# Early-fusion transformer layer with cosine attention and top-one expert feed-forward

A Trainium2 kernel in raw Bass, and a series of changes to it. Each change is traced through the code, then its result is given.

The kernel handles 128 batch items as 64 pairs of slots: each `period` runs the attention of one slot while it finishes the previous slot and prepares the next. Every engine follows the same step list from `period` and acts on the steps named in its own table; pairs 1 to 62 run in a hardware loop, the first and last are unrolled. Most kinds of tensor-engine result pass through three rotating PSUM banks, `job_banks`, filled under `job_done` and released under `job_read`, with a `Tally` counting jobs identically on the sync, vector and tensor engines. Scores go through `pair_ps`, exponentials through `probs`, and the probability-value product through `bank4` into `o_T`. Order between engines comes from semaphores; on the vector engine, `link` waits on `dve_chain` after dependent instructions.

## The inputs

The reference program's inputs, by name, type and shape:

~~~text
x: float32 [128, 3, 224, 224]
txt: float32 [128, 77, 192]
L0_tok_W: float32 [192, 768]
L0_tok_b: float32 [192]
L0_tok_pos: float32 [1, 196, 192]
L0_attn_theta: float32 [96]
L0_attn_W_combine: float32 [192, 96]
L0_ffn_router_w: float32 [192, 4]
L0_ffn_router_b: float32 [4]
L0_ffn_w1: float32 [4, 192, 192]
L0_ffn_b1: float32 [4, 192]
L0_ffn_w2: float32 [4, 192, 192]
L0_ffn_b2: float32 [4, 192]
~~~

## The kernel

This version passes the check below.

~~~python
import numpy as np
import concourse.bass as bass
from concourse import mybir
from contextlib import ExitStack
f32 = mybir.dt.float32
f16 = mybir.dt.float16
bf16 = mybir.dt.bfloat16
ALU = mybir.AluOpType
ACT = mybir.ActivationFunctionType
AX = mybir.AxisListType
B = 128
SLOTS = 2
PAIRS = B // SLOTS
D = 192
TI, TX = 196, 77
T = TI + TX
TS, NT = 98, 3
TP = TS * NT
PD = 768
KP = PD // 128
NQ, NH, DK = 96, 12, 8
NG, HG = 3, 4
KC = 128
KR = T - 2 * KC
TK = 288
NE = 4
PARTS = 3
HOT = 32 * (PARTS - 1) + NE
HC = NE * D // 128
EPS = 1e-5
TWO_PI = 6.283185307179586
ROUND = 12582912.0
CLOSED = -1e30
UNITS = 2 + NH
class At:
    def __init__(self, base, reg=None):
        self.base, self.reg = base, reg
    def n(self, per, c=0):
        v = per * self.base + c
        return v if self.reg is None else self.reg * per + v
    @property
    def first(self):
        return self.reg is None and self.base == 0
    @property
    def last(self):
        return self.reg is None and self.base == PAIRS - 1
    def next(self):
        return At(self.base + 1, self.reg)
    def prev(self):
        return At(self.base - 1, self.reg)
class Tally:
    def __init__(self, per_loop):
        self.count, self.per_loop, self.reg, self.start = 0, per_loop, None, 0
    def now(self, more=0):
        n = self.count + more
        return n if self.reg is None else self.reg * self.per_loop + n
    def add(self):
        self.count += 1
    def enter(self, reg):
        self.reg, self.start = reg, self.count
    def leave(self, turns):
        assert self.count - self.start == self.per_loop, (self.count - self.start, self.per_loop)
        self.count, self.reg = self.start + turns * self.per_loop, None
JOBS = {"patch": 1, "qaT": 1, "qbT": 1, "qfT": 1, "vT": 1, "norm": 1, "attnT": 1, "combine": 2,
        "x2T": 2, "logits": 1, "hotT": 1, "ffn2": 1}
JOBS_PER_PAIR = SLOTS * (5 + NG + 1 + 2 + 2 + 1 + 1 + NT)
BANKS = 3
assert JOBS_PER_PAIR % BANKS == 0
def period(i, s):
    last, next_ = ((i.prev(), 1), (i, 1)) if s == 0 else ((i, 0), (i.next(), 0))
    before, after = (i.prev(), s), (i.next(), s)
    has_last = not (i.first and s == 0)
    has_next = not (i.last and s == 1)
    def old(*names):
        return [(name, *last) for name in names] if has_last else []
    def new(*names):
        return [(name, *next_) for name in names] if has_next else []
    def oldest(t):
        return [] if i.first else [("ffn2", *before, t)]
    def newest(*names):
        return [] if i.last else [(name, *after) for name in names]
    between = {
        0: [("keep", i, s)],
        1: ([("norm", *last, 2)] if has_last else []) + oldest(0),
        2: old("attnT"),
        3: oldest(1),
        4: old("combine", "ln2_stats") + new("q"),
        5: old("ln2_apply") + newest("txt", "patch"),
        6: new("qa") + [("pv", i, s, 0)] + old("x2T"),
        7: new("qbT") + newest("ln1_stats"),
        8: [("norm", i, s, 0)] + new("qfT"),
        9: new("qaT"),
        10: old("logits") + [("pv", i, s, 1)],
        11: old("hotT") + newest("ln1_apply"),
        12: new("vT"),
        13: [("norm", i, s, 1)] + newest("cos")}
    for u in range(UNITS):
        yield ("score", i, s, u)
        yield from between.get(u, [])
    if has_last:
        yield ("ffn1", *last, 0)
        yield ("ffn1", *last, 1)
    yield ("pv", i, s, 2)
    if has_last:
        yield ("ffn1", *last, 2)
    yield from oldest(2)
def pair_steps(i):
    for s in range(SLOTS):
        yield from period(i, s)
def first_steps():
    g = At(0)
    for s in range(SLOTS):
        for step in ("txt", "patch", "ln1_stats", "ln1_apply", "cos"):
            yield (step, g, s)
    for step in ("q", "qa", "qbT", "qaT", "qfT", "vT"):
        yield (step, g, 0)
def last_steps():
    g = At(PAIRS - 1)
    yield ("norm", g, 1, 2)
    yield ("ffn2", g, 0, 0)
    yield ("attnT", g, 1)
    yield ("ffn2", g, 0, 1)
    yield ("combine", g, 1)
    yield ("ln2_stats", g, 1)
    yield ("ffn2", g, 0, 2)
    for step in ("ln2_apply", "x2T", "logits", "hotT"):
        yield (step, g, 1)
    for c in range(3):
        yield ("ffn1", g, 1, c)
    for t in range(NT):
        yield ("ffn2", g, 1, t)
def run_steps(eng, mine, tallies):
    def follow(steps):
        for name, i, *where in steps:
            if name in mine:
                mine[name](i, *where)
    follow(first_steps())
    follow(pair_steps(At(0)))
    turns = PAIRS - 2
    with eng.Fori(0, turns) as j:
        for t in tallies:
            t.enter(j)
        follow(pair_steps(At(1, j)))
    for t in tallies:
        t.leave(turns)
    follow(pair_steps(At(PAIRS - 1)))
    follow(last_steps())
def early_fusion_kernel(nc, patches, txt, w_patch, b_patch, pos, theta, w_combine, w_router,
                        b_router, w1, b1, w2, b2, out):
    ctx = ExitStack()
    with ctx:
        def sb(name, shape, dt=f32):
            return ctx.enter_context(nc.sbuf_tensor(name, shape, dt))
        def sem(name):
            return ctx.enter_context(nc.semaphore(name))
        w_patch_sb = sb("w_patch_sb", [128, KP, D])
        pos_sb = sb("pos_sb", [TS, 2, D])
        b_patch_sb = sb("b_patch_sb", [TS, D])
        cos_theta = sb("cos_theta", [TS, NQ])
        w_combine_sb = sb("w_combine_sb", [NQ, D])
        w_router_sb = sb("w_router_sb", [96, 2, NE])
        b_router_sb = sb("b_router_sb", [TS, NE])
        w1_sb = sb("w1_sb", [100, 2, NE * D])
        w2_sb = sb("w2_sb", [128, HC, D])
        b2_sb = sb("b2_sb", [HOT, D])
        b2_parts = sb("b2_parts", [HOT, D], bf16)
        ident = sb("ident", [128, 128])
        ident16 = sb("ident16", [128, 128], f16)
        neg_half = sb("neg_half", [TS, NT])
        half_pi = sb("half_pi", [TS, 1])
        order = sb("order", [TS, NE])
        eps = sb("eps", [TS, NT])
        zero = sb("zero", [TS, 1])
        spare = sb("spare", [1, 1])
        x_sb = sb("x_sb", [128, SLOTS, KP, TI])
        txt_sb = sb("txt_sb", [TS, SLOTS, D])
        h = sb("h", [TS, SLOTS, NT, D])
        stats1 = sb("stats1", [TS, NT, 6])
        moments1 = sb("moments1", [TS, NT, 2])
        rstd1 = sb("rstd1", [TS, SLOTS, NT])
        normed = sb("normed", [TS, NT, NQ])
        turns_sb = sb("turns_sb", [TS, NT, NQ])
        angle = sb("angle", [TS, SLOTS, NT, NQ])
        cos_x = sb("cos_x", [TS, SLOTS, NT, NQ])
        q = sb("q", [TS, SLOTS, NT, NQ])
        q_b = sb("q_b", [TS, SLOTS, NT * NH, 4, DK], f16)
        q_a = sb("q_a", [TS, SLOTS, NT * NH, 4, DK], f16)
        qa_T = sb("qa_T", [128, SLOTS, NG, TK], f16)
        qb_T = sb("qb_T", [128, SLOTS, NG, TK], f16)
        qa_rest = sb("qa_rest", [128, SLOTS, NG, 128], f16)
        q_T = sb("q_T", [NQ, SLOTS, 2 * KC + HG * 32])
        v = sb("v", [128, SLOTS, 2, NH, DK + 1])
        v_rest = sb("v_rest", [128, SLOTS, NG, 128])
        probs = sb("probs", [128, 2, HG, 2, T])
        probs_rest = sb("probs_rest", [128, SLOTS, NG, T])
        o_T = sb("o_T", [128, 2, TP])
        recip = sb("recip", [TS, NT * HG])
        attn = sb("attn", [TS, SLOTS, NT, NQ])
        attn_T = sb("attn_T", [NQ, TP])
        h1 = sb("h1", [TS, SLOTS, NT, D])
        stats2 = sb("stats2", [TS, NT, 6])
        moments2 = sb("moments2", [TS, NT, 2])
        rstd2 = sb("rstd2", [TS, SLOTS, NT])
        x2 = sb("x2", [TS, SLOTS, NT, D])
        resid = sb("resid", [TS, SLOTS, NT, D])
        x2_T = sb("x2_T", [100, 2, SLOTS, TP])
        logit = sb("logit", [TS, NT, NE])
        top = sb("top", [TS, NT])
        ranked = sb("ranked", [TS, NT, NE])
        best = sb("best", [TS, NT])
        onehot = sb("onehot", [TS, NT, 128])
        hot_T = sb("hot_T", [HOT, SLOTS, TP], bf16)
        hidden = sb("hidden", [128, HC, SLOTS, TP])
        o_sb = sb("o_sb", [TS, SLOTS, NT, D])
        pair_ps = [ctx.enter_context(nc.psum_tensor(f"pair_ps{n}", [128, 2, 512], f32)) for n in (0, 1)]
        bank4 = ctx.enter_context(nc.psum_tensor("bank4", [128, 512], f32))
        job_banks = [ctx.enter_context(nc.psum_tensor(f"job_bank{n}", [128, 512], f32)) for n in range(BANKS)]
        consts_loaded = sem("consts_loaded")
        consts_made = sem("consts_made")
        theta_cos = sem("theta_cos")
        consts_ready = sem("consts_ready")
        x_loaded = [sem(f"x_loaded{s}") for s in range(SLOTS)]
        txt_loaded = [sem(f"txt_loaded{s}") for s in range(SLOTS)]
        stored = [sem(f"stored{s}") for s in range(SLOTS)]
        txt_placed, kept = sem("txt_placed"), sem("kept")
        ln1_stats, ln1_rstd, angle_ready, cos_ready = (
            sem("ln1_stats"), sem("ln1_rstd"), sem("angle_ready"), sem("cos_ready"))
        q_split, qa_ready = sem("q_split"), sem("qa_ready")
        scores_done, exp_done = sem("scores_done"), sem("exp_done")
        pv_done, pv_read = sem("pv_done"), sem("pv_read")
        job_done, job_read = sem("job_done"), sem("job_read")
        ln2_stats, ln2_rstd, x2_ready, resid_ready = (
            sem("ln2_stats"), sem("ln2_rstd"), sem("x2_ready"), sem("resid_ready"))
        ffn1_done, gelu_done = sem("ffn1_done"), sem("gelu_done")
        dve_chain, pool_chain = sem("dve_chain"), sem("pool_chain")
        N_CONST_DMAS = 10 + NE + PARTS
        N_MADE = 27
        block = ctx.enter_context(nc.Block())
        @block.sync
        def _(sp):
            for dst, src in ((w_patch_sb[:], w_patch), (pos_sb[:], pos),
                             (b_patch_sb[:], b_patch.partition_broadcast(TS)),
                             (normed[:, 0, :], theta.partition_broadcast(TS)),
                             (w_combine_sb[:], w_combine), (w_router_sb[:], w_router),
                             (b_router_sb[:], b_router.partition_broadcast(TS)),
                             (w1_sb[0:96, 0, :], w1[0]), (w1_sb[0:96, 1, :], w1[1]),
                             (w2_sb[:], w2)):
                sp.dma_start(dst, src).then_inc(consts_loaded, 16)
            def load(i, s):
                b = i.n(SLOTS, s)
                if not i.first:
                    sp.wait_ge(ln1_stats, i.n(2, s - 1))
                sp.dma_start(x_sb[:, s], patches[b]).then_inc(x_loaded[s], 16)
                sp.dma_start(txt_sb[0:TX, s, :], txt[b]).then_inc(txt_loaded[s], 16)
            jobs = Tally(JOBS_PER_PAIR)
            def store(i, s, t):
                if t != NT - 1:
                    return
                b = i.n(SLOTS, s)
                sp.wait_ge(job_read, jobs.now())
                sp.dma_start(out[b, 0:TI].rearrange("(t p) d -> p t d", p=TS),
                             o_sb[:, s, 0:2, :]).then_inc(stored[s], 16)
                sp.dma_start(out[b, TI:T], o_sb[0:TX, s, 2, :]).then_inc(stored[s], 16)
            sp.wait_ge(consts_made, N_MADE)
            for e in range(NE):
                sp.dma_start(w1_sb[96 + e:97 + e, 1, e * D:(e + 1) * D], b1[e:e + 1, :]).then_inc(consts_loaded, 16)
            for k in range(PARTS):
                sp.dma_start(b2_sb[32 * k:32 * k + NE, :], b2).then_inc(consts_loaded, 16)
            for s in range(SLOTS):
                load(At(0), s)
            def load_next(i, s, u):
                if u == 0 and not i.last:
                    load(i.next(), s)
            def count(name):
                def step(i, *where):
                    for _ in range(JOBS[name]):
                        jobs.add()
                    if name == "ffn2":
                        store(i, *where)
                return step
            run_steps(sp, {"score": load_next} | {name: count(name) for name in JOBS}, [jobs])
            for s in range(SLOTS):
                sp.wait_ge(stored[s], 32 * PAIRS)
        @block.gpsimd
        def _(pool):
            made = [0]
            def make(ins):
                made[0] += 1
                ins.then_inc(consts_made, 1)
                pool.wait_ge(consts_made, made[0])
            make(pool.memset(ident[:], 0.0))
            make(pool.memset(ident16[:], 0.0))
            make(pool.memset(neg_half[:], -0.5))
            make(pool.memset(half_pi[:], TWO_PI / 4))
            make(pool.memset(eps[:], EPS))
            make(pool.memset(zero[:], 0.0))
            for e in range(NE):
                make(pool.memset(order[:, e:e + 1], float(NE - e)))
            make(pool.memset(txt_sb[:], 0.0))
            make(pool.memset(w1_sb[96:100, 1, :], CLOSED))
            make(pool.memset(qa_T[:], 0.0))
            make(pool.memset(qa_rest[:], 0.0))
            make(pool.memset(q_T[:], 0.0))
            make(pool.memset(v[:], 1.0))
            make(pool.memset(v_rest[:], 0.0))
            make(pool.memset(o_T[:], 1.0))
            make(pool.memset(onehot[:], 0.0))
            make(pool.memset(b2_sb[:], 0.0))
            make(pool.memset(hidden[:], 0.0))
            for m in (ident, ident16):
                make(pool.affine_select(out=m[:], in_=m[:], compare_op=ALU.not_equal, fill=1.0, base=0,
                                        pattern=[[-1, 128]], channel_multiplier=1))
            for g in range(HG):
                make(pool.memset(v_rest[32 * g:32 * g + KR, :, :, 32 * g + DK:32 * g + DK + 1], 1.0))
            assert made[0] == N_MADE, made
            chain = Tally(2 * SLOTS)
            def link(ins):
                chain.add()
                ins.then_inc(pool_chain, 1)
                pool.wait_ge(pool_chain, chain.now())
            def place_text(i, s):
                pool.wait_ge(txt_loaded[s], i.n(16, 16))
                if not i.first:
                    pool.wait_ge(kept, i.n(2, s - 1))
                pool.tensor_tensor(h[:, s, 2, :], txt_sb[:, s, :], zero[:].to_broadcast([TS, D]), ALU.add).then_inc(txt_placed, 1)
            def keep(i, s):
                pool.wait_ge(angle_ready, i.n(2, s + 1))
                if not i.first:
                    pool.wait_ge(resid_ready, i.n(2, s - 1))
                flat = "p t d -> p (t d)"
                pool.tensor_tensor(h1[:, s].rearrange(flat), h[:, s].rearrange(flat),
                                   zero[:].to_broadcast([TS, NT * D]), ALU.add).then_inc(kept, 1)
            def inverse_deviation(rstd, moments, done, stats, i, s):
                pool.wait_ge(stats, i.n(2, s + 1))
                link(pool.tensor_tensor(rstd[:, s, :], moments[:, :, 1], eps[:], ALU.add))
                pool.tensor_tensor(rstd[:, s, :], rstd[:, s, :], neg_half[:], ALU.pow).then_inc(done, 1)
            def rstd_1(i, s):
                inverse_deviation(rstd1, moments1, ln1_rstd, ln1_stats, i, s)
            def rstd_2(i, s):
                inverse_deviation(rstd2, moments2, ln2_rstd, ln2_stats, i, s)
            def residual(i, s):
                pool.wait_ge(x2_ready, i.n(2, s + 1))
                pool.tensor_tensor(resid[:, s], h1[:, s], x2[:, s], ALU.add).then_inc(resid_ready, 1)
            run_steps(pool, {"txt": place_text, "ln1_stats": rstd_1, "ln2_stats": rstd_2,
                             "keep": keep, "ln2_apply": residual}, [chain])
        @block.scalar
        def _(act):
            act.wait_ge(consts_made, N_MADE)
            act.wait_ge(theta_cos, 1)
            act.activation(cos_theta[:], cos_x[:, 0, 0, :], ACT.Sin, bias=half_pi[:, 0:1],
                           scale=-1.0).then_inc(theta_cos, 1)
            def cosine(i, s):
                act.wait_ge(angle_ready, i.n(2, s + 1))
                act.activation(cos_x[:, s], angle[:, s], ACT.Sin, bias=half_pi[:, 0:1],
                               scale=-1.0).then_inc(cos_ready, 1)
            def exponential(i, s, u):
                n = s * UNITS + u
                act.wait_ge(scores_done, i.n(2 * UNITS, n + 1))
                if u == 0 and not i.first:
                    act.wait_ge(pv_done, i.n(2 * NG, NG * (s - 1)))
                group = NG * s + (u - 2) // HG
                if u >= 2 and (u - 2) % HG == 0 and not (i.first and group < 2):
                    act.wait_ge(pv_done, i.n(2 * NG, group - 1))
                src = pair_ps[(s + u) % 2]
                if u == 0:
                    a, b = probs_rest[:, s, 0:2, :], src[:, :, 0:T]
                elif u == 1:
                    a, b = probs_rest[:, s, 2, :], src[:, 0, 0:T]
                else:
                    j, g = divmod(u - 2, HG)
                    a, b = probs[:, (NG * s + j) % 2, g], src[:, :, 0:T]
                act.activation(a, b, ACT.Exp, scale=DK ** -0.5).then_inc(exp_done, 1)
            def gelu(i, s, c):
                act.wait_ge(ffn1_done, i.n(6, 3 * s + c + 1))
                act.activation(hidden[:, 2 * c:2 * c + 2, s, 0:T], pair_ps[(s + 1 + c) % 2][:, :, 0:T],
                               ACT.Gelu).then_inc(gelu_done, 1)
            def copy_parts(i, s):
                act.wait_ge(q_split, i.n(2, s + 1))
                for part in (0, 1):
                    ins = act.copy(q_a[:, s, :, 2 * part:2 * part + 2, :],
                                   q_b[:, s, :, part, :][:, :, None, :].to_broadcast([TS, NT * NH, 2, DK]))
                ins.then_inc(qa_ready, 1)
            def read_pv(i, s, j):
                n = NG * s + j
                act.wait_ge(pv_done, i.n(2 * NG, n + 1))
                act.copy(o_T[:, n % 2, 0:T], bank4[:, 0:T]).then_inc(pv_read, 1)
            run_steps(act, {"cos": cosine, "qa": copy_parts, "score": exponential, "pv": read_pv,
                            "ffn1": gelu}, [])
        @block.vector
        def _(dve):
            chain = Tally(16 * SLOTS)
            jobs = Tally(JOBS_PER_PAIR)
            read_at = {}
            def link(ins):
                chain.add()
                ins.then_inc(dve_chain, 1)
                dve.wait_ge(dve_chain, chain.now())
            def job_result():
                bank = job_banks[jobs.count % BANKS]
                jobs.add()
                dve.wait_ge(job_done, jobs.now())
                return bank
            def reduce_angle(out, x, tmp, exact_turns):
                link(dve.tensor_scalar(tmp, x, 1 / TWO_PI, ROUND, ALU.mult, ALU.add))
                if exact_turns:
                    link(dve.tensor_scalar(tmp, tmp, ROUND, -TWO_PI, ALU.subtract, ALU.mult))
                    link(dve.tensor_tensor(tmp, tmp, x, ALU.add))
                else:
                    link(dve.tensor_scalar(out, tmp, ROUND, -6.28125, ALU.subtract, ALU.mult))
                    link(dve.tensor_tensor(x, out, x, ALU.add))
                    link(dve.tensor_scalar(tmp, tmp, ROUND, 6.28125 - TWO_PI, ALU.subtract, ALU.mult))
                    link(dve.tensor_tensor(tmp, tmp, x, ALU.add))
                return dve.scalar_tensor_tensor(out, tmp, -1.0, tmp, ALU.mult, ALU.max)
            dve.wait_ge(consts_loaded, 16 * N_CONST_DMAS)
            dve.tensor_tensor(pos_sb[:], pos_sb[:], b_patch_sb[:, None, :].to_broadcast([TS, 2, D]),
                              ALU.add).then_inc(consts_ready, 1)
            reduce_angle(cos_x[:, 0, 0, :], normed[:, 0, :], turns_sb[:, 0, :], False).then_inc(theta_cos, 1)
            dve.wait_ge(theta_cos, 2)
            dve.wait_ge(consts_made, N_MADE)
            dve.tensor_copy(b2_parts[:], b2_sb[:]).then_inc(consts_ready, 1)
            dve.wait_ge(consts_ready, 2)
            for k in range(1, PARTS):
                for q0 in range(k, PARTS):
                    rows = slice(32 * q0, min(32 * q0 + 32, HOT))
                    link(dve.tensor_tensor(b2_sb[rows, :], b2_sb[rows, :], b2_parts[rows, :], ALU.subtract))
                    dve.tensor_copy(b2_parts[rows, :], b2_sb[rows, :]).then_inc(consts_ready, 1)
                    dve.wait_ge(consts_ready, 3 + (k - 1) * (PARTS - 1) + q0 - k)
            def embed(i, s):
                if not i.first:
                    dve.wait_ge(kept, i.n(2, s - 1))
                src = job_result()[0:TS, :].rearrange("p (t c) -> p t c", t=2)[:, :, 0:D]
                dve.tensor_tensor(h[:, s, 0:2, :], src, pos_sb[:], ALU.add).then_inc(job_read, 1)
                read_at["h", s] = jobs.now()
            def moments(x, stats, mom, done):
                for t in range(NT):
                    ins = dve.bn_stats(stats[:, t, :], x[:, t, :])
                link(ins)
                dve.memset(spare[:], 0.0)
                for t in range(NT):
                    ins = dve.bn_aggr(mom[:, t, :], stats[:, t, :])
                ins.then_inc(done, 1)
            def moments_1(i, s):
                dve.wait_ge(job_read, read_at["h", s])
                dve.wait_ge(txt_placed, i.n(2, s + 1))
                moments(h[:, s], stats1, moments1, ln1_stats)
            def angles(i, s):
                dve.wait_ge(ln1_rstd, i.n(2, s + 1))
                for t in range(NT):
                    ins = dve.tensor_scalar(normed[:, t, :], h[:, s, t, 0:NQ], moments1[:, t, 0:1],
                                            rstd1[:, s, t:t + 1], ALU.subtract, ALU.mult)
                link(ins)
                reduce_angle(angle[:, s], normed[:], turns_sb[:], True).then_inc(angle_ready, 1)
            def split_q(i, s):
                dve.wait_ge(cos_ready, i.n(2, s + 1))
                link(dve.tensor_tensor(q[:, s], cos_x[:, s], cos_theta[:, None, :].to_broadcast([TS, NT, NQ]), ALU.mult))
                qv = q[:, s].rearrange("p t (h d) -> p (t h) d", d=DK)
                twice = qv[:, :, None, :].to_broadcast([TS, NT * NH, 2, DK])
                link(dve.tensor_copy(q_b[:, s, :, 0::2, :], twice))
                dve.tensor_tensor(q_b[:, s, :, 1::2, :], twice, q_b[:, s, :, 0::2, :], ALU.subtract).then_inc(q_split, 1)
            def read_parts_T(dst, src):
                return dve.tensor_copy(dst, src[:, 0:NG * TP].rearrange("p (j t) -> p j t", j=NG)[:, :, 0:T])
            def read_qaT(i, s):
                src = job_result()[:, :].bitcast(f16)
                read_parts_T(qa_T[:, s, :, 0:T], src)
                for g in range(HG):
                    part = src[32 * g:32 * g + 32, 0:NG * TP].rearrange("p (j t) -> p j t", j=NG)
                    ins = dve.tensor_copy(qa_rest[32 * g:32 * g + 32, s, :, 32 * g:32 * g + KR], part[:, :, 2 * KC:T])
                ins.then_inc(job_read, 1)
            def read_qbT(i, s):
                read_parts_T(qb_T[:, s, :, 0:T], job_result()[:, :].bitcast(f16)).then_inc(job_read, 1)
            def read_qfT(i, s):
                src = job_result()
                dve.tensor_copy(q_T[:, s, 0:2 * KC], src[0:NQ, 0:2 * KC])
                dve.tensor_copy(q_T[:, s, 2 * KC:].rearrange("p (g t) -> p g t", g=HG)[:, :, 0:KR],
                                src[0:NQ, 2 * KC:T][:, None, :].to_broadcast([NQ, HG, KR])).then_inc(job_read, 1)
            def read_vT(i, s):
                src = job_result()
                dve.tensor_copy(v[:, s, :, :, 0:DK].rearrange("p c h d -> p (c h) d"),
                                src[:, 0:2 * NQ].rearrange("p (x d) -> p x d", d=DK))
                for g in range(HG):
                    part = src[32 * g:32 * g + 32, 2 * NQ:3 * NQ].rearrange("p (j x) -> p j x", j=NG)
                    ins = dve.tensor_copy(v_rest[32 * g:32 * g + 32, s, :, 32 * g:32 * g + DK],
                                          part[:, :, DK * g:DK * g + DK])
                ins.then_inc(job_read, 1)
            def normalise(i, s, j):
                src = job_result()[0:TS, 0:NT * 128].rearrange("p (t g x) -> p t g x", t=NT, g=HG)
                dve.wait_ge(job_read, jobs.now(-1))
                link(dve.reciprocal(recip[:], src[:, :, :, DK].rearrange("p t g -> p (t g)")))
                dst = attn[:, s, :, 32 * j:32 * j + 32].rearrange("p t (g d) -> p t g d", d=DK)
                rv = recip[:].rearrange("p (t g) -> p t g", t=NT)[:, :, :, None].to_broadcast([TS, NT, HG, DK])
                dve.tensor_tensor(dst, src[:, :, :, 0:DK], rv, ALU.mult).then_inc(job_read, 1)
            def read_attnT(i, s):
                dve.tensor_copy(attn_T[:], job_result()[0:NQ, 0:TP]).then_inc(job_read, 1)
            def add_attention(i, s):
                src = job_result()[0:TS, :].rearrange("p (t c) -> p t c", t=2)[:, :, 0:D]
                dve.wait_ge(kept, i.n(2, s + 1))
                dve.tensor_tensor(h1[:, s, 0:2, :], src, h1[:, s, 0:2, :], ALU.add).then_inc(job_read, 1)
                dve.tensor_tensor(h1[:, s, 2, :], job_result()[0:TS, 0:D], h1[:, s, 2, :], ALU.add).then_inc(job_read, 1)
                read_at["h1", s] = jobs.now()
            def moments_2(i, s):
                dve.wait_ge(job_read, read_at["h1", s])
                moments(h1[:, s], stats2, moments2, ln2_stats)
            def norm_2(i, s):
                dve.wait_ge(ln2_rstd, i.n(2, s + 1))
                for t in range(NT):
                    ins = dve.tensor_scalar(x2[:, s, t, :], h1[:, s, t, :], moments2[:, t, 0:1],
                                            rstd2[:, s, t:t + 1], ALU.subtract, ALU.mult)
                ins.then_inc(x2_ready, 1)
            def read_x2T(i, s):
                for c in range(2):
                    dve.tensor_copy(x2_T[0:96, c, s, :], job_result()[0:96, 0:TP]).then_inc(job_read, 1)
            def choose(i, s):
                src = job_result()[0:TS, 0:NT * NE].rearrange("p (t e) -> p t e", e=NE)
                link(dve.tensor_tensor(logit[:], src, b_router_sb[:, None, :].to_broadcast([TS, NT, NE]), ALU.add))
                link(dve.tensor_reduce(top[:], logit[:], AX.X, ALU.max))
                link(dve.tensor_tensor(ranked[:], logit[:], top[:, :, None].to_broadcast([TS, NT, NE]), ALU.is_equal))
                link(dve.tensor_tensor(ranked[:], ranked[:], order[:, None, :].to_broadcast([TS, NT, NE]), ALU.mult))
                link(dve.tensor_reduce(best[:], ranked[:], AX.X, ALU.max))
                dve.tensor_tensor(onehot[:].rearrange("p t (k x) -> p t k x", x=32)[:, :, :, 0:NE],
                                  ranked[:, :, None, :].to_broadcast([TS, NT, 4, NE]),
                                  best[:, :, None, None].to_broadcast([TS, NT, 4, NE]),
                                  ALU.is_equal).then_inc(job_read, 1)
            def read_hotT(i, s):
                src = job_result()
                dve.tensor_copy(x2_T[96:100, 1, s, :], src[96:100, 0:TP])
                dve.tensor_copy(hot_T[:, s, :], src[0:HOT, 0:TP]).then_inc(job_read, 1)
            def finish(i, s, t):
                src = job_result()
                if t == 0:
                    dve.wait_ge(resid_ready, i.n(2, s + 1))
                    if not i.first:
                        dve.wait_ge(stored[s], i.n(32))
                dve.tensor_tensor(o_sb[:, s, t, :], src[0:TS, 0:D], resid[:, s, t, :], ALU.add).then_inc(job_read, 1)
            run_steps(dve, {"patch": embed, "ln1_stats": moments_1, "ln1_apply": angles, "q": split_q,
                            "qaT": read_qaT, "qbT": read_qbT, "qfT": read_qfT, "vT": read_vT,
                            "norm": normalise, "attnT": read_attnT,
                            "combine": add_attention, "ln2_stats": moments_2, "ln2_apply": norm_2,
                            "x2T": read_x2T, "logits": choose, "hotT": read_hotT, "ffn2": finish},
                      [chain, jobs])
        @block.tensor
        def _(pe):
            pe.wait_ge(consts_made, N_MADE)
            pe.wait_ge(consts_loaded, 16 * N_CONST_DMAS)
            jobs = Tally(JOBS_PER_PAIR)
            read_at = {}
            def job_bank():
                bank = job_banks[jobs.count % BANKS]
                jobs.add()
                if jobs.reg is not None or jobs.count > BANKS:
                    pe.wait_ge(job_read, jobs.now(-BANKS))
                return bank
            def patch(i, s):
                pe.wait_ge(x_loaded[s], i.n(16, 16))
                bank = job_bank()
                for t in range(2):
                    for k in range(KP):
                        ins = pe.matmul(bank[0:TS, 256 * t:256 * t + D], x_sb[:, s, k, TS * t:TS * t + TS],
                                        w_patch_sb[:, k, :], start=k == 0, stop=k == KP - 1)
                ins.then_inc(job_done, 1)
            def parts_T(src, s):
                dst = job_bank()[:, :].bitcast(f16)
                for j in range(NG):
                    for t in range(NT):
                        at = t * NH + HG * j
                        ins = pe.transpose(dst[:, j * TP + t * TS:j * TP + (t + 1) * TS],
                                           src[:, s, at:at + HG].rearrange("p h x d -> p (h x d)"),
                                           ident16[0:TS, 0:TS])
                ins.then_inc(job_done, 1)
            def qaT(i, s):
                pe.wait_ge(qa_ready, i.n(2, s + 1))
                parts_T(q_a, s)
            def qbT(i, s):
                pe.wait_ge(q_split, i.n(2, s + 1))
                parts_T(q_b, s)
            def qfT(i, s):
                bank = job_bank()
                for t in range(NT):
                    ins = pe.transpose(bank[0:NQ, TS * t:TS * t + TS], q[:, s, t, :], ident[0:TS, 0:TS])
                ins.then_inc(job_done, 1)
                read_at["q_T", s] = jobs.now()
            def vT(i, s):
                bank = job_bank()
                pe.wait_ge(job_read, read_at["q_T", s])
                for c in range(2):
                    pe.transpose(bank[:, NQ * c:NQ * c + NQ], q_T[:, s, KC * c:KC * c + KC], ident[0:NQ, 0:NQ])
                pe.transpose(bank[:, 2 * NQ:3 * NQ], q_T[:, s, 2 * KC:], ident[0:NQ, 0:NQ]).then_inc(job_done, 1)
            def score(i, s, u):
                n = s * UNITS + u
                if u == 0:
                    pe.wait_ge(job_read, jobs.now(0 if i.first else -1))
                if u >= 2:
                    pe.wait_ge(exp_done, i.n(2 * UNITS, n - 1))
                elif not i.first:
                    pe.wait_ge(gelu_done, i.n(6, 3 * s - 4 + u))
                elif s == 1:
                    pe.wait_ge(exp_done, i.n(2 * UNITS, UNITS - u))
                dst = pair_ps[(s + u) % 2]
                if u < 2:
                    for x, j in enumerate((0, 1) if u == 0 else (2,)):
                        ins = pe.matmul(dst[:, x, 0:T], qa_rest[:, s, j, :], qb_T[:, s, j, 0:T], start=True, stop=True)
                else:
                    j, g = divmod(u - 2, HG)
                    for c in range(2):
                        ins = pe.matmul(dst[:, c, 0:T], qa_T[32 * g:32 * g + 32, s, j, KC * c:KC * c + KC],
                                        qb_T[32 * g:32 * g + 32, s, j, 0:T], start=True, stop=True)
                ins.then_inc(scores_done, 1)
            def pv(i, s, j):
                n = NG * s + j
                pe.wait_ge(exp_done, i.n(2 * UNITS, UNITS * s + 2 + HG * (j + 1)))
                if n > 0 or not i.first:
                    pe.wait_ge(pv_read, i.n(2 * NG, n))
                pe.matmul(bank4[:, 0:T], v_rest[:, s, j, :], probs_rest[:, s, j, :], start=True, stop=False)
                for c in range(2):
                    for g in range(HG):
                        ins = pe.matmul(bank4[32 * g:32 * g + DK + 1, 0:T], v[:, s, c, HG * j + g, :],
                                        probs[:, n % 2, g, c, :], start=False, stop=c == 1)
                ins.then_inc(pv_done, 1)
            def norm(i, s, j):
                pe.wait_ge(pv_read, i.n(2 * NG, NG * s + j + 1))
                bank = job_bank()
                for t in range(NT):
                    ins = pe.transpose(bank[0:TS, 128 * t:128 * t + 128],
                                       o_T[:, (NG * s + j) % 2, TS * t:TS * t + TS], ident[:])
                ins.then_inc(job_done, 1)
                read_at["attn", s] = jobs.now()
            def attnT(i, s):
                bank = job_bank()
                pe.wait_ge(job_read, read_at["attn", s])
                for t in range(NT):
                    ins = pe.transpose(bank[0:NQ, TS * t:TS * t + TS], attn[:, s, t, :], ident[0:TS, 0:TS])
                ins.then_inc(job_done, 1)
                read_at["attn_T", s] = jobs.now()
            def combine(i, s):
                for tiles in ((0, 1), (2,)):
                    bank = job_bank()
                    pe.wait_ge(job_read, read_at["attn_T", s])
                    for x, t in enumerate(tiles):
                        ins = pe.matmul(bank[0:TS, 256 * x:256 * x + D], attn_T[:, TS * t:TS * t + TS],
                                        w_combine_sb[:], start=True, stop=True)
                    ins.then_inc(job_done, 1)
            def x2T(i, s):
                pe.wait_ge(x2_ready, i.n(2, s + 1))
                for c in range(2):
                    bank = job_bank()
                    for t in range(NT):
                        ins = pe.transpose(bank[0:96, TS * t:TS * t + TS], x2[:, s, t, 96 * c:96 * c + 96],
                                           ident[0:TS, 0:TS])
                    ins.then_inc(job_done, 1)
                read_at["x2_T", s] = jobs.now()
            def logits(i, s):
                bank = job_bank()
                pe.wait_ge(job_read, read_at["x2_T", s])
                for t in range(NT):
                    for c in range(2):
                        ins = pe.matmul(bank[0:TS, NE * t:NE * t + NE], x2_T[0:96, c, s, TS * t:TS * t + TS],
                                        w_router_sb[:, c, :], start=c == 0, stop=c == 1)
                ins.then_inc(job_done, 1)
                read_at["onehot", s] = jobs.now()
            def hotT(i, s):
                bank = job_bank()
                pe.wait_ge(job_read, read_at["onehot", s])
                for t in range(NT):
                    ins = pe.transpose(bank[0:100, TS * t:TS * t + TS], onehot[:, t, 0:100], ident[0:TS, 0:TS])
                ins.then_inc(job_done, 1)
                read_at["hot_T", s] = jobs.now()
            def ffn1(i, s, c):
                dst = pair_ps[(s + 1 + c) % 2]
                if c == 0:
                    pe.wait_ge(job_read, read_at["hot_T", s])
                if c == 2 or (i.last and s == 1):
                    pe.wait_ge(gelu_done, i.n(6, 3 * s - 1 + c))
                else:
                    pe.wait_ge(exp_done, i.n(2 * UNITS, (s + 2) * UNITS - 1 + c))
                for x in range(2):
                    m = 128 * (2 * c + x)
                    pe.matmul(dst[:, x, 0:T], w1_sb[0:96, 0, m:m + 128], x2_T[0:96, 0, s, 0:T],
                              start=True, stop=False)
                    ins = pe.matmul(dst[:, x, 0:T], w1_sb[0:100, 1, m:m + 128], x2_T[0:100, 1, s, 0:T],
                                    start=False, stop=True)
                ins.then_inc(ffn1_done, 1)
            def ffn2(i, s, t):
                if t == 0:
                    pe.wait_ge(gelu_done, i.n(6, 3 * s + 3))
                dst = job_bank()[0:TS, 0:D]
                tok = slice(TS * t, TS * t + TS)
                for m in range(HC):
                    pe.matmul(dst, hidden[:, m, s, tok], w2_sb[:, m, :], start=m == 0, stop=False)
                pe.matmul(dst, hot_T[:, s, tok], b2_parts[:], start=False, stop=True).then_inc(job_done, 1)
            run_steps(pe, {"patch": patch, "qaT": qaT, "qbT": qbT, "qfT": qfT, "vT": vT, "score": score,
                           "pv": pv, "norm": norm, "attnT": attnT, "combine": combine, "x2T": x2T,
                           "logits": logits, "hotT": hotT, "ffn1": ffn1, "ffn2": ffn2}, [jobs])
def kernel(x, txt, L0_tok_W, L0_tok_b, L0_tok_pos, L0_attn_theta, L0_attn_W_combine, L0_ffn_router_w,
           L0_ffn_router_b, L0_ffn_w1, L0_ffn_b1, L0_ffn_w2, L0_ffn_b2):
    import concourse.bacc as bacc
    from concourse.bass_utils import run_bass_kernel_spmd
    x = np.asarray(x)
    side = x.shape[-1] // 16
    patches = x.reshape(B, 3, side, 16, side, 16).transpose(0, 1, 3, 5, 2, 4).reshape(B, KP, 128, TI)
    arrays = {
        "patches": patches.transpose(0, 2, 1, 3),
        "txt": np.asarray(txt),
        "w_patch": np.asarray(L0_tok_W).T.reshape(KP, 128, D).transpose(1, 0, 2),
        "b_patch": np.asarray(L0_tok_b),
        "pos": np.asarray(L0_tok_pos).reshape(2, TS, D).transpose(1, 0, 2),
        "theta": np.asarray(L0_attn_theta),
        "w_combine": np.asarray(L0_attn_W_combine).T,
        "w_router": np.asarray(L0_ffn_router_w).reshape(2, 96, NE).transpose(1, 0, 2),
        "b_router": np.asarray(L0_ffn_router_b),
        "w1": np.asarray(L0_ffn_w1).transpose(1, 0, 2).reshape(2, 96, NE * D),
        "b1": np.asarray(L0_ffn_b1),
        "w2": np.asarray(L0_ffn_w2).reshape(HC, 128, D).transpose(1, 0, 2),
        "b2": np.asarray(L0_ffn_b2),
    }
    arrays = {k: np.ascontiguousarray(a) for k, a in arrays.items()}
    nc = bacc.Bacc("TRN2", target_bir_lowering=False, num_devices=1)
    aps = {k: nc.dram_tensor(k, a.shape, f32, kind="ExternalInput").ap() for k, a in arrays.items()}
    out = nc.dram_tensor("out", (B, T, D), f32, kind="ExternalOutput").ap()
    early_fusion_kernel(nc, out=out, **aps)
    r = run_bass_kernel_spmd(nc, [arrays], core_ids=[0])
    return r.results[0]["out"]
~~~

## The check

Each version is built for the chip and then run in the instruction-level simulator with its race detector on. The run must end, and the outputs must be finite and agree with the reference within bounds. A version can fail by a data race (a PSUM bank conflict among them), a semaphore race, a deadlock, NaN or inf, wrong values, a read of memory that it has not written, or a refusal by the build. The simulator fills memory that was never written with NaN and refuses most reads of bytes that still belong to an earlier tile.

## Change 1, to the kernel above

~~~diff
--- before.py
+++ after.py
@@ -88,9 +88,9 @@
         5: old("ln2_apply") + newest("txt", "patch"),
         6: new("qa") + [("pv", i, s, 0)] + old("x2T"),
         7: new("qbT") + newest("ln1_stats"),
-        8: [("norm", i, s, 0)] + new("qfT"),
-        9: new("qaT"),
-        10: old("logits") + [("pv", i, s, 1)],
+        8: [("norm", i, s, 0)] + old("logits"),
+        9: new("qfT", "qaT"),
+        10: [("pv", i, s, 1)],
         11: old("hotT") + newest("ln1_apply"),
         12: new("vT"),
         13: [("norm", i, s, 1)] + newest("cos")}
~~~

The change issues `logits` two units earlier, right after `norm` 0 of the period's own slot, and issues `qfT` one unit later, just ahead of `qaT`. Two things are to be checked: whether every job still takes the same `job_banks` entry and `job_read` count on all engines that tally jobs, and whether `logits` and `vT` still read `x2_T` and `q_T` only after their copies have landed.

All engines follow the one generator `period`. Counted from the start of a full period, its 18 jobs are now `norm` 1, `ffn2` 2, `attnT` 3, `ffn2` 4, `combine` 5 and 6, `patch` 7, `x2T` 8 and 9, `qbT` 10, `norm` 11, `logits` 12, `qfT` 13, `qaT` 14, `hotT` 15, `vT` 16, `norm` 17, `ffn2` 18. `job_bank`, `job_result` and the sync engine's `count` all add in that order. `JOBS_PER_PAIR` stays 36, a multiple of `BANKS = 3`, so `jobs.count % BANKS` names the same bank on every engine and every turn.

`logits` waits for `read_at["x2_T", s]`, which is 9, the second `read_x2T` copy. Its own `job_bank` asks for 12 - 3 = 9 as well, and the vector engine reaches that copy before jobs 10 to 12, so no circle forms.

`vT` waits for `read_at["q_T", s]`, now 13. That increment sits on the second of the two copies in `read_qfT`, on a strict FIFO queue, so all of `q_T[:, s]` has landed before the transposes read it.

Verdict: it passes the check.

Result: the version passed the check.

## Change 2, on top of change 1

~~~diff
--- before.py
+++ after.py
@@ -380,12 +380,7 @@
                     ins = act.copy(q_a[:, s, :, 2 * part:2 * part + 2, :],
                                    q_b[:, s, :, part, :][:, :, None, :].to_broadcast([TS, NT * NH, 2, DK]))
                 ins.then_inc(qa_ready, 1)
-            def read_pv(i, s, j):
-                n = NG * s + j
-                act.wait_ge(pv_done, i.n(2 * NG, n + 1))
-                act.copy(o_T[:, n % 2, 0:T], bank4[:, 0:T]).then_inc(pv_read, 1)
-            run_steps(act, {"cos": cosine, "qa": copy_parts, "score": exponential, "pv": read_pv,
-                            "ffn1": gelu}, [])
+            run_steps(act, {"cos": cosine, "qa": copy_parts, "score": exponential, "ffn1": gelu}, [])
         @block.vector
         def _(dve):
             chain = Tally(16 * SLOTS)
@@ -482,9 +477,12 @@
                     ins = dve.tensor_copy(v_rest[32 * g:32 * g + 32, s, :, 32 * g:32 * g + DK],
                                           part[:, :, DK * g:DK * g + DK])
                 ins.then_inc(job_read, 1)
+            def read_pv(i, s, j):
+                n = NG * s + j
+                dve.wait_ge(pv_done, i.n(2 * NG, n + 1))
+                dve.tensor_copy(o_T[:, n % 2, 0:T], bank4[:, 0:T]).then_inc(pv_read, 1)
             def normalise(i, s, j):
                 src = job_result()[0:TS, 0:NT * 128].rearrange("p (t g x) -> p t g x", t=NT, g=HG)
-                dve.wait_ge(job_read, jobs.now(-1))
                 link(dve.reciprocal(recip[:], src[:, :, :, DK].rearrange("p t g -> p (t g)")))
                 dst = attn[:, s, :, 32 * j:32 * j + 32].rearrange("p t (g d) -> p t g d", d=DK)
                 rv = recip[:].rearrange("p (t g) -> p t g", t=NT)[:, :, :, None].to_broadcast([TS, NT, HG, DK])
@@ -533,7 +531,7 @@
                 dve.tensor_tensor(o_sb[:, s, t, :], src[0:TS, 0:D], resid[:, s, t, :], ALU.add).then_inc(job_read, 1)
             run_steps(dve, {"patch": embed, "ln1_stats": moments_1, "ln1_apply": angles, "q": split_q,
                             "qaT": read_qaT, "qbT": read_qbT, "qfT": read_qfT, "vT": read_vT,
-                            "norm": normalise, "attnT": read_attnT,
+                            "pv": read_pv, "norm": normalise, "attnT": read_attnT,
                             "combine": add_attention, "ln2_stats": moments_2, "ln2_apply": norm_2,
                             "x2T": read_x2T, "logits": choose, "hotT": read_hotT, "ffn2": finish},
                       [chain, jobs])
~~~

The change moves `read_pv`, the copy of `bank4` into `o_T`, from the scalar to the vector engine and drops the `job_read` wait in `normalise`. Two things are to be checked: whether the previous `normalise` has finished reading `recip` before `reciprocal` rewrites it, and whether the vector engine's wait on `pv_done` never holds back a `job_read` that the awaited `pv` needs.

The last multiply of `normalise` reads `recip`; `reciprocal` in the next call rewrites it. The step list alternates: `pv` 0 at unit 6, `norm` 0 at 8, `pv` 1 at 10, `norm` 1 at 13, `pv` 2 after the units, `norm` 2 at unit 1 of the next period. So one `read_pv` copy always lies between two `normalise` calls. The tensor engine's `norm` waits for that copy through `pv_read`, and `job_result` waits for that `norm` through `job_done`. The Trainium skill's page "PSUM — Partial Sum Buffer" says the vector engine's queue is a strict FIFO, so the copy's increment follows the multiply, and `reciprocal` follows both.

At `pv` number n of a pair the vector engine waits for `pv_done` 6i + n + 1. That `pv` needs `pv_read` 6i + n, the exponentials of the period's first 6, 10 or 14 units, and, as the tensor engine issues in order, the waits of the steps ahead of it in the list, `job_read` among them. The scalar engine's waits before those exponentials, on `scores_done`, `q_split`, `angle_ready`, `ffn1_done` and older `pv_done`, also name earlier steps. The vector engine has issued its share of all of them before `read_pv`, so no circle closes.

Verdict: it passes the check.

Result: the version passed the check.

## Change 3, on top of change 2

~~~diff
--- before.py
+++ after.py
@@ -280,7 +280,7 @@
                 return step
             run_steps(sp, {"score": load_next} | {name: count(name) for name in JOBS}, [jobs])
             for s in range(SLOTS):
-                sp.wait_ge(stored[s], 32 * PAIRS)
+                sp.wait_ge(stored[s], 32 * PAIRS + 1)
         @block.gpsimd
         def _(pool):
             made = [0]
@@ -420,6 +420,8 @@
                     link(dve.tensor_tensor(b2_sb[rows, :], b2_sb[rows, :], b2_parts[rows, :], ALU.subtract))
                     dve.tensor_copy(b2_parts[rows, :], b2_sb[rows, :]).then_inc(consts_ready, 1)
                     dve.wait_ge(consts_ready, 3 + (k - 1) * (PARTS - 1) + q0 - k)
+            for s in range(SLOTS):
+                dve.memset(spare[:], 0.0).then_inc(stored[s], 1)
             def embed(i, s):
                 if not i.first:
                     dve.wait_ge(kept, i.n(2, s - 1))
@@ -526,8 +528,7 @@
                 src = job_result()
                 if t == 0:
                     dve.wait_ge(resid_ready, i.n(2, s + 1))
-                    if not i.first:
-                        dve.wait_ge(stored[s], i.n(32))
+                    dve.wait_ge(stored[s], i.n(32, 1))
                 dve.tensor_tensor(o_sb[:, s, t, :], src[0:TS, 0:D], resid[:, s, t, :], ALU.add).then_inc(job_read, 1)
             run_steps(dve, {"patch": embed, "ln1_stats": moments_1, "ln1_apply": angles, "q": split_q,
                             "qaT": read_qaT, "qbT": read_qbT, "qfT": read_qfT, "vT": read_vT,
~~~

The change has the vector engine add one to each `stored[s]` through a memset of `spare`, and makes `finish` and the final wait count that one. Two things are to be checked: whether the successive memsets of `spare` are ordered as their shared bytes require, and whether `stored[s]` reaches `i.n(32, 1)` only after that memset and all earlier pairs' stores have completed.

The added start-up loop has one statement, `dve.memset(spare[:], 0.0).then_inc(stored[s], 1)`, issued for s = 0 and then directly for s = 1. `spare` is `[1, 1]`, so both write the same 4 bytes. The wait ahead of the loop, on `consts_ready`, ends at 3 + 2 + 0 = 5 and covers only instructions issued ahead of the loop. The first memset signals `stored[0]`, and the second is issued without waiting for it.

The Trainium skill's page "VectorE: DVE Perf Modes" says the drain between two vector ops is no data-visibility fence, so issue order does not stand in for a semaphore. The second write of `spare` is unsynchronised with the first: a data race. The memsets in `moments` differ, because `link(ins)` waits on a later instruction first. Both start-up memsets store 0.0, so on a chip either order leaves the same value; the detector's rule is what breaks.

The count itself is right: before `finish` of pair p, `stored[s]` can reach at most 32p + 1, exactly `i.n(32, 1)`. The race on `spare` still fails the version.

Verdict: it fails with a data race.

Result: the version failed with a data race.

~~~text
RaceCondition: Single-core race (core 0)
WRITE(spare) without proper synchronization with prior op WRITE(spare) which is DVE instruction #15, but this WRITE is only synchronized with DVE instructions through #14.
Prior Instruction I-729 : DVE Memset wait:S[consts_ready]>=5 out=[dt.float32@spare_set:[[1, 1], [1, 1]]] mode=Const constant=0  update:S[stored0]++1
Current Instruction I-730 : DVE Memset out=[dt.float32@spare_set:[[1, 1], [1, 1]]] mode=Const constant=0  update:S[stored1]++1
~~~

## Change 4, on top of change 2

~~~diff
--- before.py
+++ after.py
@@ -280,7 +280,7 @@
                 return step
             run_steps(sp, {"score": load_next} | {name: count(name) for name in JOBS}, [jobs])
             for s in range(SLOTS):
-                sp.wait_ge(stored[s], 32 * PAIRS)
+                sp.wait_ge(stored[s], 32 * PAIRS + 1)
         @block.gpsimd
         def _(pool):
             made = [0]
@@ -420,6 +420,8 @@
                     link(dve.tensor_tensor(b2_sb[rows, :], b2_sb[rows, :], b2_parts[rows, :], ALU.subtract))
                     dve.tensor_copy(b2_parts[rows, :], b2_sb[rows, :]).then_inc(consts_ready, 1)
                     dve.wait_ge(consts_ready, 3 + (k - 1) * (PARTS - 1) + q0 - k)
+            for s in range(SLOTS):
+                dve.memset(o_sb[:, s], 0.0).then_inc(stored[s], 1)
             def embed(i, s):
                 if not i.first:
                     dve.wait_ge(kept, i.n(2, s - 1))
@@ -526,8 +528,7 @@
                 src = job_result()
                 if t == 0:
                     dve.wait_ge(resid_ready, i.n(2, s + 1))
-                    if not i.first:
-                        dve.wait_ge(stored[s], i.n(32))
+                    dve.wait_ge(stored[s], i.n(32, 1))
                 dve.tensor_tensor(o_sb[:, s, t, :], src[0:TS, 0:D], resid[:, s, t, :], ALU.add).then_inc(job_read, 1)
             run_steps(dve, {"patch": embed, "ln1_stats": moments_1, "ln1_apply": angles, "q": split_q,
                             "qaT": read_qaT, "qbT": read_qbT, "qfT": read_qfT, "vT": read_vT,
~~~

The change clears `o_sb[:, s]` at start-up, adds one to `stored[s]` for it, and makes `finish` and the final wait count that one. Two things are to be checked: whether `stored[s]` reaches `i.n(32, 1)` only after the memset and all earlier pairs' stores have completed, and whether each memset of `o_sb[:, s]` is complete before `finish` first writes that slot.

`store` issues two DMAs of 16 for each pair and slot, so 32 per pair, and the memset adds 1. The sync engine issues the stores of pair p only after `sp.wait_ge(job_read, jobs.now())`, which counts the write of `finish` at t = 2. When `finish` waits at t = 0 of pair p, the increments available are therefore 1 + 32p, and `i.n(32, 1)` asks for all of them. For p = 1 that is 33 = 1 + 16 + 16; one missing engine increment leaves 32. The Trainium skill's page "DMA: Bandwidth & Descriptors" says only the full 16 means the data has landed, and here the full sum is required. The final wait, 32 · 64 + 1 = 2049, is again the whole total.

The two memsets cover `o_sb[:, 0]` and `o_sb[:, 1]`, 3 × 192 floats per partition each, with no byte in common, so they need no order between themselves. The first `finish` of a slot comes in the first loop turn, with `At(0, j)` and j = 0, so it waits for 1. Only that slot's memset can supply it, on completion. The writes at t = 1 and 2 are issued behind the same wait.

Verdict: it passes the check.

Result: the version passed the check.
